# A change to a kernel

A Trainium2 kernel in raw Bass. Each change is traced through the code before it is run; then its result is given, and at the end why.

## The kernel

This version passes the check below. Parts that the changes do not touch are left out, as marked.

~~~python
from contextlib import ExitStack
import concourse.bass as bass
from concourse import mybir
F32 = mybir.dt.float32
F16 = mybir.dt.float16
I32 = mybir.dt.int32
U32 = mybir.dt.uint32
ALU = mybir.AluOpType
ACT = mybir.ActivationFunctionType
AX_X = mybir.AxisListType.X
P = 128
LN_EPS = 1e-5
RMS_EPS = 1e-8
TOP_K = 4
CAP_FACTOR = 4
class Tile:
    def __init__(self, t):
        self.t = t
        self.b = t % 2
        self.r3 = t % 3
        self.r4 = t % 4
        self.r8 = t % 8
def pipelined(n, depth, step):
    for i in range(n + depth):
        def tile_of(skew, more=0):
            return Tile(i - skew) if 0 <= i - skew < n + more else None
        step(tile_of)
def wait(eng, sem, count, most=None):
    if count > 0:
        eng.wait_ge(sem, count if most is None else min(count, most))
def build(nc, X, Wq, Wv, q_norm_w, v_norm_w, Wg, W1, W2, W3, Ws1, Ws2, Ws3, out):
    B, L, D = X.shape
    H, d = q_norm_w.shape
    E = Wg.shape[1]
    F = W1.shape[2]
    FS = Ws1.shape[1]
    T = B * L
    NT = T // P
    NTB = L // P
    KC = D // P
    FC = FS // P
    PAIRS = T * TOP_K
    CAP = CAP_FACTOR * PAIRS // E
    NJ = PAIRS // P + E
    STR = T + P
    RW = D + E + E
    DST = D + E
    ROWS = T * TOP_K
    NR = 2 * H + 1
    LAG = 3
    HG = P // d
    NP_ = H // 2
    PB = 16
    ZC = 32
    TG = 512
    NG = T // TG
    assert D == 256 and d == 16 and F == 128 and FS == 256 and E == 32
    ctx = ExitStack()
    with ctx:
        def sb(name, shape, dt=F32):
            return ctx.enter_context(nc.sbuf_tensor(name, shape, dt))
        def pb(name):
            return ctx.enter_context(nc.psum_tensor(name, [P, 512], F32))
        def sem(name):
            return ctx.enter_context(nc.semaphore(name))
        xs = nc.dram_tensor("xs", [E * STR + P, RW], F32).ap()
        ys = nc.dram_tensor("ys", [ROWS + 2 * E * P, D], F32).ap()
        x_tiles = X.rearrange("b (t p) c -> p (b t) c", p=P)
        out_tiles = out.rearrange("b (t p) c -> (b t) p c", p=P)
        xall = sb("xall", [P, NT, D])
# ... lines 71 to 73 left out
        ws13 = sb("ws13", [P, KC, 2, FS])
        ws2 = sb("ws2", [P, FC, D])
        ident = sb("ident", [P, P])
# ... lines 77 to 128 left out
        cut = [0]
        def part(width):
            cut[0] += width
            assert cut[0] <= E * D
            return arena[:, cut[0] - width:cut[0]]
# ... lines 134 to 145 left out
        sg = sb("sg", [P, FC, TG])
        gsh = sb("gsh", [P, 2, FC, TG])
# ... lines 148 to 157 left out
        parts = w13[:].rearrange("p e k n f -> p (e k n f)").rearrange("p (b k c) -> p b k c", b=PB, k=TOP_K)
# ... lines 159 to 170 left out
        stj = sb("stj", [P, 2])
        jrel = sb("jrel", [P, 2])
        ebj = sb("ebj", [P, 2])
        blk = sb("blk", [P, 2])
        ejc = sb("ejc", [P, 2])
        erow = head_mask[0:1].rearrange("p g c -> p (g c)").bitcast(I32)
        brow = w_bd[0:1, 0, :].bitcast(I32)
        pT0, pT1, pQV, pO = pb("pT0"), pb("pT1"), pb("pQV"), pb("pO")
        pS = [pb(f"pS{j}") for j in range(4)]
        names = """x_first x_second x_rest w_in wc_in wg_in ident_done consts_pool consts_dve zeros_dve wt_ps wt_done
            stats1 mean1 var1_done rstd1 nb1_done xn_done xnT_ps xnT_done qv_ps sq_done ss_done ln_done guess_done newta newtb rms_done
            qn_done v_done qT_ps qm_done qT_done state_ps state_done scores_ps masked o1_ps o_ps oT_done
            ot_ps x2_done stats2 mean2 var2_done nb2_done xr_done x2T_ps x2T_done logits_ps
            lg_done max_done nmx_done v8_done repl_done exp_done rin_done prob_done mask_done
            mcum_done rank_ps rk_done vm_done p8_done pos_done dest_done ys_zeroed
            w13_in w2_in ws_in h_ps silu_done gsh_done z_ps z_done
            cnt_ps tabs pads_known spare_stored tab_blk row_ps erow_done brow_done
            xT_ps xT_done hb_ps sge_done ge_done gT_ps gT_done y_ps y_done parts_sum half_sum summed s_copied masked_pool""".split()
        S = {n: sem(n) for n in names}
        scattered = [sem(f"scattered{b}") for b in range(8)]
        loaded = [sem(f"loaded{b}") for b in range(8)]
        y_out = [sem(f"y_out{b}") for b in range(8)]
        padded = [sem(f"padded{b}") for b in range(8)]
        parts_in = [sem(f"parts_in{b}") for b in range(PB)]
        final = [sem(f"final{b}") for b in range(2)]
        lead_a = 6
        NPRE = 2
        AHEAD = 4
        QT = TG // P
        POOL_CONSTS = 19
        DVE_CONSTS = 17
        block = ctx.enter_context(nc.Block())
        @block.sync
        def _(sp):
            sp.dma_start(xall[:, 0:4, :], x_tiles[:, 0:4, :]).then_inc(S["x_first"], 16)
            sp.dma_start(wq_in, Wq.rearrange("(k p) c -> p k c", p=P)).then_inc(S["w_in"], 16)
            sp.dma_start(wv_in, Wv.rearrange("(k p) c -> p k c", p=P)).then_inc(S["w_in"], 16)
            sp.dma_start(xall[:, 4:8, :], x_tiles[:, 4:8, :]).then_inc(S["x_second"], 16)
            for wc, w in ((wqc, q_norm_w), (wvc, v_norm_w)):
                for g in range(KC):
                    sp.dma_start(wc[:, g:g + 1], w[g * HG:(g + 1) * HG, :].rearrange("h e -> (h e)").unsqueeze(1)
                                 ).then_inc(S["wc_in"], 16)
            sp.dma_start(wg[:], Wg.rearrange("(k p) e -> p k e", p=P)).then_inc(S["wg_in"], 16)
            sp.dma_start(xall[:, 8:NT, :], x_tiles[:, 8:NT, :]).then_inc(S["x_rest"], 16)
            for n, w in enumerate((Ws1, Ws3)):
                sp.dma_start(ws13[:, :, n, :], w.rearrange("(k p) f -> p k f", p=P)).then_inc(S["ws_in"], 16)
            sp.dma_start(ws2[:], Ws2.rearrange("(k p) c -> p k c", p=P)).then_inc(S["ws_in"], 16)
            for n, w in enumerate((W1, W3)):
                for k in range(KC):
# ... lines 220 to 225 left out
            for n in range(ZC):
                sp.wait_ge(S["xr_done"], n + 1)
                sp.dma_start(ys_rows[:, n, :], zero).then_inc(S["ys_zeroed"], 16)
            sp.wait_ge(S["pads_known"], 1)
            for b in range(8):
                sp.wait_ge(scattered[b], 64 * NT // 8)
            pad_at = [sp.alloc_register(f"pad_at{n}") for n in range(4)]
            def store_pad(e):
                sp.reg_load(pad_at[e % 4], pad_i[0:1, e:e + 1])
                at = nc.s_assert_within(sp.snap(pad_at[e % 4]), 0, E * STR, skip_runtime_bounds_check_because="a place of the table")
                sp.dma_start(xs[bass.ds(at, P)], padrow[:]).then_inc(padded[e % 8], 16)
# ... lines 237 to 253 left out
            for t in range(NT + PB):
                if t >= PB:
                    sp.wait_ge(S["summed"], t - PB + 1)
                    sp.dma_start(out_tiles[t - PB], xall[:, t - PB, :]).then_inc(final[t % 2], 16)
                if t < NT:
                    sp.dma_start(parts[:, t % PB, :, :], ys_tiles[t]).then_inc(parts_in[t % PB], 16)
            for b in range(2):
                sp.wait_ge(final[b], 16 * NT // 2)
        @block.gpsimd
        def _(pool):
            def pool_wait(sem, count):
                wait(pool, sem, count)
            pool.memset(ident[:], 0.0).then_inc(S["ident_done"], 1)
            pool.wait_ge(S["ident_done"], 1)
            pool.affine_select(out=ident[:], in_=ident[:], compare_op=ALU.not_equal, fill=1.0, base=0,
                               pattern=[[-1, P]], channel_multiplier=1).then_inc(S["ident_done"], 1)
            c = [0]
            def chain(ins):
                c[0] += 1
                ins.then_inc(S["consts_pool"], 1)
                pool.wait_ge(S["consts_pool"], c[0])
            def rstd1(g):
                pool_wait(S["mean1"], 4 * g + 4)
                pool.tensor_scalar(var1[:], mv1[:, 4 * g:4 * g + 4, 1], LN_EPS, None, ALU.add).then_inc(S["var1_done"], 1)
                pool_wait(S["var1_done"], g + 1)
                pool.tensor_tensor(rs1[:, 4 * g:4 * g + 4], var1[:], minus_half[:], ALU.pow).then_inc(S["rstd1"], 1)
# ... lines 280 to 303 left out
            def scatter(a, k):
                pool.indirect_dma_start(out=xs, out_offset=bass.IndirectOffsetOnAxis(ap=posi[:, a.r8, k:k + 1], axis=0),
                                        in_=xr[:, a.r8, :], in_offset=None).then_inc(scattered[a.r8], 16)
# ... lines 307 to 325 left out
            pipelined(NT, 7, step)
            pool.wait_ge(S["ys_zeroed"], 16 * ZC)
            for j in range(NJ):
                pool.wait_ge(S["y_done"], j + 1)
                pool.indirect_dma_start(out=ys, out_offset=bass.IndirectOffsetOnAxis(ap=dst[:, j % 8:j % 8 + 1], axis=0),
                                        in_=y[:, j % 8, :], in_offset=None).then_inc(y_out[j % 8], 16)
            for t in range(NT):
                pool.wait_ge(parts_in[t % PB], 16 * (t // PB + 1))
                pool.tensor_tensor(parts[:, t % PB, 0:2, :], parts[:, t % PB, 0:2, :], parts[:, t % PB, 2:4, :], ALU.add
                                   ).then_inc(S["parts_sum"], 1)
        @block.scalar
        def _(act):
            act.preload_act_table_set("natural_log_exp_and_others")
            for k in range(KC):
                act.wait_ge(S["wt_ps"], k + 1)
                act.copy(wqv[:, k, :], (pT0, pT1)[k][:]).then_inc(S["wt_done"], 1)
            def copy_scores(a, j):
                wait(act, S["scores_ps"], 4 * a.t + j + 1)
                wait(act, S["o_ps"], a.t)
                act.copy(s_sb[:, j].rearrange("p g r l -> p (g r l)"), pS[j][:]).then_inc(S["s_copied"], 1)
            def step(tile_of):
                if (a := tile_of(0)) is not None:
# ... lines 348 to 379 left out
                if (a := tile_of(0)) is not None:
                    wait(act, S["xnT_ps"], a.t + 1)
                    wait(act, S["scores_ps"], 4 * (a.t - 2))
                    act.copy(xnT[:, a.r3], pT0[:, 0:D].rearrange("p (g m) -> p g m", g=KC)).then_inc(S["xnT_done"], 1)
                if (a := tile_of(2)) is not None:
                    copy_scores(a, 1)
                if (a := tile_of(5)) is not None:
                    wait(act, S["logits_ps"], a.t + 1)
                    wait(act, S["mask_done"], a.t - 1)
                    wait(act, S["max_done"], a.t - 1)
                    act.copy(lg[:, a.b, :], pT0[:, D:D + E]).then_inc(S["lg_done"], 1)
                if (a := tile_of(2)) is not None:
                    copy_scores(a, 0)
                if (a := tile_of(1)) is not None:
                    wait(act, S["qT_ps"], a.t + 1)
                    wait(act, S["o1_ps"], a.t)
                    act.copy(qT, pT0[:, 0:D].rearrange("p (g m) -> p g m", g=KC)).then_inc(S["qT_done"], 1)
                    wait(act, S["scores_ps"], 4 * a.t)
                    for r in range(2):
# ... lines 399 to 407 left out
                if (a := tile_of(0)) is not None:
                    wait(act, S["qv_ps"], a.t + 1)
                    wait(act, S["ss_done"], a.t)
                    act.activation(sq, pQV[:], ACT.Square, scale=float(d) ** -0.5).then_inc(S["sq_done"], 1)
                if (a := tile_of(6)) is not None:
                    wait(act, S["rank_ps"], a.t + 1)
                    wait(act, S["vm_done"], a.t)
                    act.copy(rk[:], pT0[:, D + E:D + 2 * E]).then_inc(S["rk_done"], 1)
            act.wait_ge(S["wc_in"], 64)
            pipelined(NT, 7, step)
            act.preload_act_table(ACT.Silu)
            def shared_silu(g):
                for m in range(FC):
                    wait(act, S["h_ps"], FC * g + m + 1)
                    wait(act, S["gsh_done"], FC * (g - 1) + m + 1)
                    act.activation(sg[:, m, :], pS[2 * m][:], ACT.Silu).then_inc(S["silu_done"], 1)
            for g in range(NPRE):
                shared_silu(g)
            number = [act.alloc_register(f"act_expert{n}") for n in range(4)]
            act.wait_ge(S["erow_done"], 1)
            def expert_step(tile_of):
                if (a := tile_of(0)) is not None:
                    wait(act, S["xT_ps"], a.t + 1)
                    wait(act, S["hb_ps"], a.t - 1)
                    act.copy(xgT[:, a.b], (pT0, pQV)[a.b][:, 0:D].rearrange("p (g m) -> p g m", g=KC)).then_inc(S["xT_done"], 1)
                if (a := tile_of(1)) is not None:
                    wait(act, S["hb_ps"], a.t + 1)
                    wait(act, S["ge_done"], a.t - 1)
                    act.activation(sge[:, a.b, :], pS[a.b][:, 0:F], ACT.Silu).then_inc(S["sge_done"], 1)
                if (a := tile_of(3)) is not None:
                    act.reg_load(number[a.r4], erow[0:1, a.t:a.t + 1])
                    e = nc.s_assert_within(act.snap(number[a.r4]), 0, E - 1, skip_runtime_bounds_check_because="the table holds experts 0 .. E-1 only")
                    wait(act, S["y_ps"], a.t + 1)
                    wait(act, y_out[a.r8], 16 * (a.t // 8))
                    act.copy(dst[:, a.r8:a.r8 + 1], xg[:, a.r8, bass.ds(e + DST, 1)])
                    act.activation(y[:, a.r8, :], pS[2 + a.b][:, 0:D], ACT.Copy, scale=xg[:, a.r8, bass.ds(e + D, 1)]
                                   ).then_inc(S["y_done"], 1)
            pipelined(NJ, 3, expert_step)
            for g in range(NPRE, NG):
                shared_silu(g)
        @block.tensor
        def _(pe):
            pe.wait_ge(S["w_in"], 32)
            pe.wait_ge(S["ident_done"], 2)
            for k in range(KC):
                for n, w in enumerate((wq_in, wv_in)):
                    for o in range(KC):
                        at = n * D + o * P
                        last = pe.transpose((pT0, pT1)[k][:, at:at + P], w[:, o, k * P:(k + 1) * P], ident[:])
                last.then_inc(S["wt_ps"], 1)
            pe.wait_ge(S["wt_done"], KC)
            def shared_half(g, m, n):
                wait(pe, S["gsh_done"], FC * (g - 1) + m + 1)
                for k in range(KC):
                    last = pe.matmul(pS[2 * m + n][:], ws13[:, k, n, m * P:(m + 1) * P],
                                     x2T_all[:, k, g * TG:(g + 1) * TG], start=(k == 0), stop=(k == KC - 1))
                if n == 1:
                    last.then_inc(S["h_ps"], 1)
            def shared_h(g, m):
                shared_half(g, m, 0)
                shared_half(g, m, 1)
            def shared_z(g):
                pe.wait_ge(S["gsh_done"], FC * (g + 1))
                for q in range(QT):
                    wait(pe, S["z_done"], QT * g + q - 1)
                    for m in range(FC):
                        last = pe.matmul((pQV, pO)[q % 2][:, 0:D], gsh[:, g % 2, m, q * P:(q + 1) * P], ws2[:, m, :],
                                         start=(m == 0), stop=(m == FC - 1))
                    last.then_inc(S["z_ps"], 1)
            def step(tile_of):
                if (a := tile_of(5)) is not None:
                    wait(pe, S["xr_done"], a.t + 1)
                    wait(pe, S["rk_done"], a.t - 1)
                    wait(pe, S["qm_done"], a.t + 4, NT)
                    for c in range(KC):
                        last = pe.transpose(pT0[:, c * P:(c + 1) * P], xr[:, a.r8, c * P:(c + 1) * P], ident[:])
                    last.then_inc(S["x2T_ps"], 1)
                if (a := tile_of(2)) is not None:
                    if a.t == 0:
                        pe.wait_ge(S["consts_dve"], DVE_CONSTS)
                    wait(pe, S["qm_done"], a.t + 1)
                    wait(pe, S["masked"], 2 * a.t)
                    wait(pe, S["s_copied"], 2 * a.t)
                    for g in range(KC):
                        for j in range(4):
                            last = pe.matmul(pS[j][:, g * 256:(g + 1) * 256], xnT[32 * j:32 * j + 32, a.r3, g, :],
                                             qm[32 * j:32 * j + 32, :, g, :], start=(g == 0), stop=True,
                                             skip_group_check=True)
                            if g == KC - 1:
                                last.then_inc(S["scores_ps"], 1)
                if (a := tile_of(0)) is not None:
# ... lines 499 to 501 left out
                    for g in range(KC):
                        last = pe.transpose(pT0[:, g * P:(g + 1) * P], xn[:, a.r3, g * P:(g + 1) * P], ident[:])
                    last.then_inc(S["xnT_ps"], 1)
                if (a := tile_of(3)) is not None:
                    wait(pe, S["oT_done"], a.t + 1)
                    for g in range(KC):
                        last = pe.transpose(pO[:, D + g * P:D + (g + 1) * P], oT[:, g, :], ident[:])
                    last.then_inc(S["ot_ps"], 1)
                    if a.t == NT - 1:
                        pe.wait_ge(S["ws_in"], 48)
                        pe.wait_ge(S["masked"], 2 * NT)
                        pe.wait_ge(S["s_copied"], 2 * NT)
                        shared_h(0, 0)
                if (a := tile_of(2)) is not None:
                    wait(pe, S["v_done"], a.t + 1)
                    wait(pe, S["state_done"], a.t)
                    for g in range(KC):
                        last = pe.matmul(pT1[:, g * P:(g + 1) * P], xn[:, a.r3, g * P:(g + 1) * P],
                                         vp[:, a.b, 4 * g:4 * g + 4, 0:3:2, :], start=(a.t % NTB == 0 and g == 0), stop=True,
                                         skip_group_check=True)
                    last.then_inc(S["state_ps"], 1)
                if (a := tile_of(5)) is not None:
                    if a.t == 0:
                        pe.wait_ge(S["wg_in"], 16)
                    wait(pe, S["x2T_done"], a.t + 1)
                    wait(pe, S["xnT_done"], a.t + 6, NT)
                    for k in range(KC):
                        last = pe.matmul(pT0[:, D:D + E], x2T_all[:, k, a.t * P:(a.t + 1) * P], wg[:, k, :],
                                         start=(k == 0), stop=(k == KC - 1))
                    last.then_inc(S["logits_ps"], 1)
                    if a.t == NT - 1:
                        shared_half(0, 1, 0)
                if (a := tile_of(2)) is not None:
                    wait(pe, S["qT_done"], a.t + 1)
                    wait(pe, S["state_done"], a.t)
                    wait(pe, S["x2_done"], a.t)
                    for g in range(KC):
                        last = pe.matmul(pO[:, g * P:(g + 1) * P], w_bd[:, a.b, g * P:(g + 1) * P], qT[:, g, :],
                                         start=(g == 0), stop=False, skip_group_check=True)
                    last.then_inc(S["o1_ps"], 1)
                if (a := tile_of(1)) is not None:
# ... lines 543 to 545 left out
                    for g in range(KC):
                        last = pe.transpose(pT0[:, g * P:(g + 1) * P], qn[:, a.b, g * P:(g + 1) * P], ident[:])
                    last.then_inc(S["qT_ps"], 1)
                if (a := tile_of(0)) is not None:
                    wait(pe, S["xnT_done"], a.t + 1)
                    wait(pe, S["qn_done"], a.t)
                    wait(pe, S["v_done"], a.t)
                    for k in range(KC):
                        last = pe.matmul(pQV[:], xnT[:, a.r3, k, :], wqv[:, k, :], start=(k == 0), stop=(k == KC - 1))
                    last.then_inc(S["qv_ps"], 1)
                if (a := tile_of(6)) is not None:
                    wait(pe, S["mask_done"], a.t + 1)
                    wait(pe, S["mcum_done"], a.t)
                    wait(pe, S["qm_done"], a.t + 6, NT)
                    wait(pe, S["lg_done"], a.t + 2, NT)
                    pe.matmul(pT0[:, D + E:D + 2 * E], tri16[:], mask[:, a.b, :], start=True, stop=False)
                    pe.matmul(pT0[:, D + E:D + 2 * E], ones16[:], mcum[:, a.b, :], start=False, stop=True).then_inc(S["rank_ps"], 1)
                if (a := tile_of(2)) is not None:
                    wait(pe, S["masked"], 2 * a.t + 2)
                    wait(pe, S["masked_pool"], 2 * a.t + 2)
                    for g in range(KC):
                        for r in range(2):
                            for j in range(4):
                                last = pe.matmul(pO[32 * j:32 * j + 32, g * P:(g + 1) * P],
                                                 vp[:, a.b, 4 * g + j, r:r + 2, :], s_sb[:, j, g, r, :],
                                                 start=False, stop=(r == 1), skip_group_check=True)
                    last.then_inc(S["o_ps"], 1)
            pipelined(NT, 7, step)
            pe.wait_ge(S["mcum_done"], NT)
            pe.wait_ge(S["rk_done"], NT)
            pe.matmul(pT0[:, 0:E], ones16[:], mcum[:, NT % 2, :], start=True, stop=True).then_inc(S["cnt_ps"], 1)
            pe.wait_ge(S["x2_done"], NT)
            pe.wait_ge(S["x2T_done"], NT)
            pe.wait_ge(S["v_done"], NT)
            pe.wait_ge(S["state_done"], NT)
            shared_half(0, 1, 1)
            pe.wait_ge(S["tab_blk"], 1)
            for n in range(2):
                pe.matmul(pT1[0:1, n * P:(n + 1) * P], ejc[:, n:n + 1], ident[:], start=True, stop=True)
            for n in range(2):
                last = pe.matmul(pT0[0:1, n * P:(n + 1) * P], blk[:, n:n + 1], ident[:], start=True, stop=True)
            last.then_inc(S["row_ps"], 1)
            for g in range(1, NPRE):
                for m in range(FC):
                    shared_h(g, m)
                shared_z(g - 1)
            shared_z(NPRE - 1)
            pe.wait_ge(S["erow_done"], 1)
            pe.wait_ge(S["brow_done"], 1)
            pe.wait_ge(S["w13_in"], 16 * 2 * KC)
            pe.wait_ge(S["w2_in"], 16)
            pe.wait_ge(S["gsh_done"], FC * NPRE)
            pe.wait_ge(S["z_done"], QT * NPRE)
            number = [pe.alloc_register(f"expert{n}") for n in range(4)]
            def expert_of(a):
                return nc.s_assert_within(pe.snap(number[a.r4]), 0, E - 1, skip_runtime_bounds_check_because="the table holds experts 0 .. E-1 only")
            def expert_step(tile_of):
                if (a := tile_of(0)) is not None:
                    pe.reg_load(number[a.r4], erow[0:1, a.t:a.t + 1])
                    wait(pe, loaded[a.r8], 16 * (a.t // 8 + 1))
                    wait(pe, S["xT_done"], a.t - 1)
                    for g in range(KC):
                        last = pe.transpose((pT0, pQV)[a.b][:, g * P:(g + 1) * P], xg[:, a.r8, g * P:(g + 1) * P], ident[:])
                    last.then_inc(S["xT_ps"], 1)
                if (a := tile_of(1)) is not None:
                    e = expert_of(a)
                    wait(pe, S["xT_done"], a.t + 1)
                    wait(pe, S["ge_done"], a.t - 1)
                    for k in range(KC):
                        last = pe.matmul(pS[a.b][:, 0:2 * F], xgT[:, a.b, k, :],
                                         w13[:, bass.ds(e, 1), k, :, :].rearrange("p a n f -> p (a n f)"),
                                         start=(k == 0), stop=(k == KC - 1))
                    last.then_inc(S["hb_ps"], 1)
                if (a := tile_of(2)) is not None:
                    wait(pe, S["ge_done"], a.t + 1)
                    wait(pe, S["gT_done"], a.t - 1)
                    pe.transpose((pT1, pO)[a.b][:, 0:P], ge[:, a.b, :], ident[:]).then_inc(S["gT_ps"], 1)
                if (a := tile_of(3)) is not None:
                    e = expert_of(a)
                    wait(pe, S["gT_done"], a.t + 1)
                    wait(pe, S["y_done"], a.t - 1)
                    pe.matmul(pS[2 + a.b][:, 0:D], geT[:, a.b, :],
                              w2[:, bass.ds(e, 1), :].rearrange("p a c -> p (a c)"), start=True, stop=True
                              ).then_inc(S["y_ps"], 1)
# ... lines 630 to 639 left out
        def _(dve):
            c = [0]
            def chain(ins):
                c[0] += 1
                ins.then_inc(S["consts_dve"], 1)
                dve.wait_ge(S["consts_dve"], c[0])
            def stats1(t):
                wait(dve, S["mean1"], t)
                dve.bn_stats(st[:], xall[:, t, :]).then_inc(S["stats1"], 1)
            def mean1(t):
                wait(dve, S["stats1"], t + 1)
                dve.bn_aggr(mv1[:, t, :], st[:]).then_inc(S["mean1"], 1)
            def bias1(g):
                wait(dve, S["rstd1"], g + 1)
                dve.scalar_tensor_tensor(out=nb1[:, 4 * g:4 * g + 4], in0=mv1[:, 4 * g:4 * g + 4, 0], scalar=-1.0,
                                         in1=rs1[:, 4 * g:4 * g + 4], op0=ALU.mult, op1=ALU.mult).then_inc(S["nb1_done"], 1)
            dve.memset(vp, 0.0)
            dve.memset(w_bd[:], 0.0)
# ... lines 658 to 690 left out
            def mask_scores(a, j):
                wait(dve, S["scores_ps"], 4 * a.t + j + 1)
                wait(dve, S["o_ps"], a.t)
                dve.tensor_tensor(s_sb[:, j].rearrange("p g r l -> p (g r) l"), pS[j][:].rearrange("p (n l) -> p n l", l=P),
                                  tri[:].unsqueeze(1).to_broadcast([P, 4, P]), ALU.mult).then_inc(S["masked"], 1)
            def step(tile_of):
                if (a := tile_of(1)) is not None:
# ... lines 698 to 701 left out
                if (a := tile_of(7)) is not None:
                    wait(dve, S["rk_done"], a.t + 1)
                    wait(dve, S["mask_done"], a.t + 1)
                    dve.tensor_tensor(vm[:], mask[:, a.b, :], rk[:], ALU.mult).then_inc(S["vm_done"], 1)
                    wait(dve, S["vm_done"], a.t + 1)
                    dve.max(p8[:], vm[:]).then_inc(S["p8_done"], 1)
# ... lines 708 to 715 left out
                if (a := tile_of(6)) is not None:
                    wait(dve, S["max_done"], a.t + 1)
                    wait(dve, S["exp_done"], a.t - 1)
                    dve.tensor_scalar(nmx[:, a.b:a.b + 1], m8[:, 0:1], -1.0, None, ALU.mult).then_inc(S["nmx_done"], 1)
                    dve.tensor_copy(v8[:, a.b, 0:TOP_K], m8[:, 0:TOP_K]).then_inc(S["v8_done"], 1)
                    wait(dve, S["v8_done"], a.t + 1)
                    dve.match_replace(lgr[:], v8[:, a.b, :], lg[:, a.b, :], -3.0e38).then_inc(S["repl_done"], 1)
                if (a := tile_of(1, LAG)) is not None:
# ... lines 724 to 726 left out
                    dve.scalar_tensor_tensor(out=newt[:, 0, cols], in0=ss[:, a.r4, cols], scalar=RMS_EPS, in1=guess[:, cols],
                                             op0=ALU.add, op1=ALU.mult).then_inc(S["newta"], 1)
                    wait(dve, S["newta"], a.t + 1)
                    dve.scalar_tensor_tensor(out=newt[:, 1, cols], in0=newt[:, 0, cols], scalar=-0.5, in1=guess[:, cols],
                                             op0=ALU.mult, op1=ALU.mult).then_inc(S["newtb"], 1)
                    wait(dve, S["newtb"], a.t + 1)
                    dve.scalar_tensor_tensor(out=rr[:, a.b, cols], in0=newt[:, 1, cols], scalar=1.5, in1=guess[:, cols],
                                             op0=ALU.add, op1=ALU.mult).then_inc(S["rms_done"], 1)
                if (a := tile_of(3)) is not None:
                    wait(dve, S["ot_ps"], a.t + 1)
                    dve.tensor_tensor(xall[:, a.t, :], xall[:, a.t, :], pO[:, D:2 * D], ALU.add).then_inc(S["x2_done"], 1)
                if (a := tile_of(1)) is not None:
                    wait(dve, S["rms_done"], a.t + 1)
                    wait(dve, S["qT_ps"], a.t - 1)
                    dve.tensor_tensor(qn[:, a.b, :].rearrange("p (h e) -> p h e", e=d), pQV[:, 0:D].rearrange("p (h e) -> p h e", e=d),
                                      rr[:, a.b, 0:H].unsqueeze(2).to_broadcast([P, H, d]), ALU.mult).then_inc(S["qn_done"], 1)
                    wait(dve, S["o_ps"], a.t - 1)
                    wait(dve, S["state_ps"], a.t - 1)
                    dve.tensor_tensor(vp[:, a.b, :, 0:3:2, :], pQV[:, D:2 * D].rearrange("p (n r e) -> p n r e", r=2, e=d),
                                      rr[:, a.b, H:2 * H].rearrange("p (n r) -> p n r", r=2).unsqueeze(3).to_broadcast([P, NP_, 2, d]),
                                      ALU.mult).then_inc(S["v_done"], 1)
                if (a := tile_of(3)) is not None:
                    wait(dve, S["x2_done"], a.t + 1)
                    dve.bn_stats(st2[:], xall[:, a.t, :]).then_inc(S["stats2"], 1)
                if (a := tile_of(4)) is not None:
                    wait(dve, S["rms_done"], a.t + 1 + LAG)
                    wait(dve, S["xr_done"], a.t - 1)
                    dve.scalar_tensor_tensor(out=nb2[:, a.b:a.b + 1], in0=mv2[:, a.t % 8, 0:1], scalar=-1.0,
                                             in1=rr[:, (a.t + LAG) % 2, 2 * H:NR], op0=ALU.mult, op1=ALU.mult).then_inc(S["nb2_done"], 1)
                if (a := tile_of(2)) is not None:
                    mask_scores(a, 2)
# ... lines 758 to 769 left out
                if (a := tile_of(6)) is not None:
                    wait(dve, S["rin_done"], a.t + 1)
                    dve.tensor_scalar(xr[:, a.r8, D:D + E], ex[:, a.b, :], rin[:], None, ALU.mult).then_inc(S["prob_done"], 1)
                if (a := tile_of(3)) is not None:
                    wait(dve, S["mean2"], a.t + 1)
# ... lines 775 to 780 left out
                if (a := tile_of(6)) is not None:
                    wait(dve, S["mask_done"], a.t + 1)
                    wait(dve, S["mcum_done"], a.t)
                    wait(dve, S["rank_ps"], a.t)
                    dve.tensor_tensor(mcum[:, 1 - a.b, :], mcum[:, a.b, :], mask[:, a.b, :], ALU.add
                                      ).then_inc(S["mcum_done"], 1)
                if (a := tile_of(2)) is not None:
                    wait(dve, S["state_ps"], a.t + 1)
                    wait(dve, S["o1_ps"], a.t)
                    dve.scalar_tensor_tensor(out=w_bd[:, 1 - a.b, :], in0=pT1[:, 0:D], scalar=0.0 if (a.t + 1) % NTB == 0 else 1.0,
                                             in1=head_mask[:].rearrange("p g c -> p (g c)"), op0=ALU.mult, op1=ALU.mult
                                             ).then_inc(S["state_done"], 1)
                if (n := tile_of(-lead_a)) is not None:
                    mean1(n.t)
                if (a := tile_of(0)) is not None and a.t % 4 == 2 and a.t + 2 < NT:
                    bias1((a.t + 2) // 4)
                if (a := tile_of(6)) is not None:
                    dve.tensor_tensor_scan(xr[:, a.r8, DST:DST + E], ones_f[:], mask[:, a.b, :], dst_f[:, a.t:a.t + 1],
                                           ALU.mult, ALU.add).then_inc(S["dest_done"], 1)
            pipelined(NT, 7, step)
            r = [0]
            def tab(ins):
                r[0] += 1
                ins.then_inc(S["tabs"], 1)
                dve.wait_ge(S["tabs"], r[0])
            dve.wait_ge(S["spare_stored"], 16)
            tab(dve.tensor_scalar(padrow[:, DST:DST + E], padrow[:, DST:DST + E], -float(E * P), None, ALU.add))
            dve.wait_ge(S["cnt_ps"], 1)
            tab(dve.tensor_tensor(pad_f[:], pT0[:, 0:E], ecap[:], ALU.min))
            dve.tensor_copy(pad_i[:], pad_f[:]).then_inc(S["pads_known"], 1)
            tab(dve.tensor_tensor(ntf[:], pad_f[:], ebase[:], ALU.subtract))
            tab(dve.tensor_scalar(cnt_i[:], ntf[:], 1.0, float(P - 1), ALU.max, ALU.add))
            tab(dve.tensor_scalar(nt_i[:], cnt_i[:], 7, None, ALU.logical_shift_right))
            tab(dve.tensor_copy(ntf[:], nt_i[:]))
            tab(dve.tensor_tensor_scan(endt[:], ones_f[:], ntf[:], 0.0, ALU.mult, ALU.add))
            for n in range(2):
                tab(dve.tensor_scalar(behind[:, n, :], endt[:], jc[:, n:n + 1], None, ALU.is_le))
            tab(dve.tensor_reduce(ej[:], behind[:], AX_X, ALU.add))
            tab(dve.tensor_tensor(bnt[:], behind[:], ntf[:].unsqueeze(1).to_broadcast([P, 2, E]), ALU.mult))
            tab(dve.tensor_reduce(stj[:], bnt[:], AX_X, ALU.add))
            tab(dve.tensor_tensor(jrel[:], jc[:], stj[:], ALU.subtract))
            tab(dve.tensor_scalar(jrel[:], jrel[:], float(P), None, ALU.mult))
            tab(dve.scalar_tensor_tensor(out=ebj[:], in0=ej[:], scalar=float(STR), in1=jrel[:], op0=ALU.mult, op1=ALU.add))
            tab(dve.tensor_scalar(blk[:], ebj[:], float(E * STR), None, ALU.min))
            tab(dve.scalar_tensor_tensor(out=spare[:], in0=ej[:], scalar=float(E), in1=jm[:], op0=ALU.is_ge, op1=ALU.mult))
            dve.tensor_tensor(ejc[:], ej[:], spare[:], ALU.add).then_inc(S["tab_blk"], 1)
            dve.wait_ge(S["row_ps"], 1)
            dve.tensor_copy(brow[:], pT0[0:1, 0:256]).then_inc(S["brow_done"], 1)
            dve.tensor_copy(erow[:], pT1[0:1, 0:256]).then_inc(S["erow_done"], 1)
            def shared_gate(g):
                for m in range(FC):
                    wait(dve, S["silu_done"], FC * g + m + 1)
                    wait(dve, S["z_ps"], QT * (g - 1))
                    dve.tensor_tensor(gsh[:, g % 2, m, :], sg[:, m, :], pS[2 * m + 1][:], ALU.mult).then_inc(S["gsh_done"], 1)
            def shared_add(g):
                for q in range(QT):
                    t = g * QT + q
                    wait(dve, S["z_ps"], t + 1)
                    dve.tensor_tensor(xall[:, t, :], xall[:, t, :], (pQV, pO)[q % 2][:, 0:D], ALU.add).then_inc(S["z_done"], 1)
            def parts_add(g):
                for t in range(g * QT, (g + 1) * QT):
                    wait(dve, S["parts_sum"], t + 1)
                    dve.tensor_tensor(parts[:, t % PB, 0, :], parts[:, t % PB, 0, :], parts[:, t % PB, 1, :], ALU.add
                                      ).then_inc(S["half_sum"], 1)
                for t in range(g * QT, (g + 1) * QT):
                    wait(dve, S["z_done"], t + 1)
                    wait(dve, S["half_sum"], t + 1)
                    dve.tensor_tensor(xall[:, t, :], xall[:, t, :], parts[:, t % PB, 0, :], ALU.add).then_inc(S["summed"], 1)
            dve.wait_ge(S["ys_zeroed"], 16 * ZC)
            for g in range(NPRE):
                shared_gate(g)
                if g > 0:
                    shared_add(g - 1)
            shared_add(NPRE - 1)
            def expert_step(tile_of):
                if (a := tile_of(2)) is not None:
                    wait(dve, S["gT_ps"], a.t + 1)
                    wait(dve, S["y_ps"], a.t - 1)
                    dve.tensor_copy(geT[:, a.b, :], (pT1, pO)[a.b][:, 0:P]).then_inc(S["gT_done"], 1)
                if (a := tile_of(1)) is not None:
                    wait(dve, S["sge_done"], a.t + 1)
                    wait(dve, S["gT_ps"], a.t - 1)
                    dve.tensor_tensor(ge[:, a.b, :], sge[:, a.b, :], pS[a.b][:, F:2 * F], ALU.mult).then_inc(S["ge_done"], 1)
            pipelined(NJ, 3, expert_step)
            for b in range(8):
                dve.wait_ge(y_out[b], 16 * NJ // 8)
            shared_gate(NPRE)
            for g in range(NG):
                if NPRE + 1 + g < NG:
                    shared_gate(NPRE + 1 + g)
                if NPRE + g < NG:
                    shared_add(NPRE + g)
                parts_add(g)
_INS = ["L0_attn_X", "L0_attn_Wq", "L0_attn_Wv", "L0_attn_q_norm_w", "L0_attn_v_norm_w", "L0_ffn_Wg", "L0_ffn_W1",
        "L0_ffn_W2", "L0_ffn_W3", "L0_ffn_Ws1", "L0_ffn_Ws2", "L0_ffn_Ws3"]
def kernel(**inputs):
# ... lines 877 to 882 left out
    for name in _INS:
        a = _np.ascontiguousarray(inputs[name])
        arrays[f"in_{name}"] = a
        args.append(nc.dram_tensor(f"in_{name}", a.shape, _mybir.dt.from_np(a.dtype), kind="ExternalInput").ap())
    shape = inputs["L0_attn_X"].shape
    args.append(nc.dram_tensor("out", shape, _mybir.dt.float32, kind="ExternalOutput").ap())
# ... lines 889 to 892 left out
~~~

## The check

Each version is built for the chip and then run in the instruction-level simulator with its race detector on. The run must end, and the outputs must be finite and agree with the reference within bounds. A version can fail by a data race, a semaphore race, a deadlock, NaN or inf, wrong values, a read of memory that it has not written, or a refusal by the build. The simulator fills memory that was never written with NaN and refuses most reads of bytes that still belong to an earlier tile.

## Change 1, to the kernel above

~~~diff
--- before.py
+++ after.py
@@ -177,6 +177,10 @@
         brow = w_bd[0:1, 0, :].bitcast(I32)
         pT0, pT1, pQV, pO = pb("pT0"), pb("pT1"), pb("pQV"), pb("pO")
         pS = [pb(f"pS{j}") for j in range(4)]
+        early = {(1, 0, 0): pQV, (1, 0, 1): pO, (1, 1, 0): pT1, (1, 1, 1): pS[0], (2, 0, 0): pS[2], (2, 0, 1): pS[1],
+                 (2, 1, 0): pS[3], (2, 1, 1): pT1}
+        def h_bank(g, m, n):
+            return early.get((g, m, n), pS[2 * m + n])
         names = """x_first x_second x_rest w_in wc_in wg_in ident_done consts_pool consts_dve zeros_dve wt_ps wt_done
             stats1 mean1 var1_done rstd1 nb1_done xn_done xnT_ps xnT_done qv_ps sq_done ss_done ln_done guess_done newta newtb rms_done
             qn_done v_done qT_ps qm_done qT_done state_ps state_done scores_ps masked o1_ps o_ps oT_done
@@ -194,7 +198,7 @@
         parts_in = [sem(f"parts_in{b}") for b in range(PB)]
         final = [sem(f"final{b}") for b in range(2)]
         lead_a = 6
-        NPRE = 2
+        NPRE = 3
         AHEAD = 4
         QT = TG // P
         POOL_CONSTS = 19
@@ -420,7 +424,7 @@
                 for m in range(FC):
                     wait(act, S["h_ps"], FC * g + m + 1)
                     wait(act, S["gsh_done"], FC * (g - 1) + m + 1)
-                    act.activation(sg[:, m, :], pS[2 * m][:], ACT.Silu).then_inc(S["silu_done"], 1)
+                    act.activation(sg[:, m, :], h_bank(g, m, 0)[:], ACT.Silu).then_inc(S["silu_done"], 1)
             for g in range(NPRE):
                 shared_silu(g)
             number = [act.alloc_register(f"act_expert{n}") for n in range(4)]
@@ -457,13 +461,13 @@
                 last.then_inc(S["wt_ps"], 1)
             pe.wait_ge(S["wt_done"], KC)
             def shared_half(g, m, n):
-                wait(pe, S["gsh_done"], FC * (g - 1) + m + 1)
                 for k in range(KC):
-                    last = pe.matmul(pS[2 * m + n][:], ws13[:, k, n, m * P:(m + 1) * P],
+                    last = pe.matmul(h_bank(g, m, n)[:], ws13[:, k, n, m * P:(m + 1) * P],
                                      x2T_all[:, k, g * TG:(g + 1) * TG], start=(k == 0), stop=(k == KC - 1))
                 if n == 1:
                     last.then_inc(S["h_ps"], 1)
             def shared_h(g, m):
+                pe.wait_ge(S["gsh_done"], FC * (g - 1) + m + 1)
                 shared_half(g, m, 0)
                 shared_half(g, m, 1)
             def shared_z(g):
@@ -482,6 +486,8 @@
                     for c in range(KC):
                         last = pe.transpose(pT0[:, c * P:(c + 1) * P], xr[:, a.r8, c * P:(c + 1) * P], ident[:])
                     last.then_inc(S["x2T_ps"], 1)
+                    if a.t == NT - 1:
+                        shared_half(0, 1, 1)
                 if (a := tile_of(2)) is not None:
                     if a.t == 0:
                         pe.wait_ge(S["consts_dve"], DVE_CONSTS)
@@ -508,10 +514,9 @@
                         last = pe.transpose(pO[:, D + g * P:D + (g + 1) * P], oT[:, g, :], ident[:])
                     last.then_inc(S["ot_ps"], 1)
                     if a.t == NT - 1:
-                        pe.wait_ge(S["ws_in"], 48)
                         pe.wait_ge(S["masked"], 2 * NT)
                         pe.wait_ge(S["s_copied"], 2 * NT)
-                        shared_h(0, 0)
+                        shared_half(0, 0, 0)
                 if (a := tile_of(2)) is not None:
                     wait(pe, S["v_done"], a.t + 1)
                     wait(pe, S["state_done"], a.t)
@@ -529,8 +534,13 @@
                         last = pe.matmul(pT0[:, D:D + E], x2T_all[:, k, a.t * P:(a.t + 1) * P], wg[:, k, :],
                                          start=(k == 0), stop=(k == KC - 1))
                     last.then_inc(S["logits_ps"], 1)
+                    if a.t == NT - 3:
+                        shared_half(0, 0, 1)
+                    if a.t == NT - 2:
+                        shared_half(0, 1, 0)
                     if a.t == NT - 1:
-                        shared_half(0, 1, 0)
+                        pe.wait_ge(S["x2_done"], NT)
+                        shared_half(1, 0, 1)
                 if (a := tile_of(2)) is not None:
                     wait(pe, S["qT_done"], a.t + 1)
                     wait(pe, S["state_done"], a.t)
@@ -554,6 +564,10 @@
                         last = pe.matmul(pQV[:], xnT[:, a.r3, k, :], wqv[:, k, :], start=(k == 0), stop=(k == KC - 1))
                     last.then_inc(S["qv_ps"], 1)
                 if (a := tile_of(6)) is not None:
+                    if a.t == NT - 5:
+                        pe.wait_ge(S["ws_in"], 48)
+                        pe.wait_ge(S["v_done"], NT)
+                        shared_half(1, 0, 0)
                     wait(pe, S["mask_done"], a.t + 1)
                     wait(pe, S["mcum_done"], a.t)
                     wait(pe, S["qm_done"], a.t + 6, NT)
@@ -574,22 +588,27 @@
             pe.wait_ge(S["mcum_done"], NT)
             pe.wait_ge(S["rk_done"], NT)
             pe.matmul(pT0[:, 0:E], ones16[:], mcum[:, NT % 2, :], start=True, stop=True).then_inc(S["cnt_ps"], 1)
-            pe.wait_ge(S["x2_done"], NT)
             pe.wait_ge(S["x2T_done"], NT)
-            pe.wait_ge(S["v_done"], NT)
             pe.wait_ge(S["state_done"], NT)
-            shared_half(0, 1, 1)
+            shared_half(1, 1, 0)
+            pe.wait_ge(S["silu_done"], 1)
+            shared_half(1, 1, 1)
+            pe.wait_ge(S["silu_done"], 2)
+            shared_half(2, 0, 0)
+            pe.wait_ge(S["gsh_done"], 1)
+            shared_half(2, 0, 1)
             pe.wait_ge(S["tab_blk"], 1)
             for n in range(2):
-                pe.matmul(pT1[0:1, n * P:(n + 1) * P], ejc[:, n:n + 1], ident[:], start=True, stop=True)
+                pe.matmul(pT0[0:1, D + n * P:D + (n + 1) * P], ejc[:, n:n + 1], ident[:], start=True, stop=True)
             for n in range(2):
                 last = pe.matmul(pT0[0:1, n * P:(n + 1) * P], blk[:, n:n + 1], ident[:], start=True, stop=True)
             last.then_inc(S["row_ps"], 1)
-            for g in range(1, NPRE):
-                for m in range(FC):
-                    shared_h(g, m)
-                shared_z(g - 1)
-            shared_z(NPRE - 1)
+            pe.wait_ge(S["gsh_done"], 3)
+            shared_z(0)
+            shared_half(2, 1, 0)
+            shared_z(1)
+            shared_half(2, 1, 1)
+            shared_z(2)
             pe.wait_ge(S["erow_done"], 1)
             pe.wait_ge(S["brow_done"], 1)
             pe.wait_ge(S["w13_in"], 16 * 2 * KC)
@@ -798,6 +817,27 @@
                     dve.tensor_tensor_scan(xr[:, a.r8, DST:DST + E], ones_f[:], mask[:, a.b, :], dst_f[:, a.t:a.t + 1],
                                            ALU.mult, ALU.add).then_inc(S["dest_done"], 1)
             pipelined(NT, 7, step)
+            def half_gate(g, m):
+                wait(dve, S["silu_done"], FC * g + m + 1)
+                wait(dve, S["z_ps"], QT * (g - 1))
+                dve.tensor_tensor(gsh[:, g % 2, m, :], sg[:, m, :], h_bank(g, m, 1)[:], ALU.mult).then_inc(S["gsh_done"], 1)
+            def shared_gate(g):
+                for m in range(FC):
+                    half_gate(g, m)
+            def shared_add(g):
+                for q in range(QT):
+                    t = g * QT + q
+                    wait(dve, S["z_ps"], t + 1)
+                    dve.tensor_tensor(xall[:, t, :], xall[:, t, :], (pQV, pO)[q % 2][:, 0:D], ALU.add).then_inc(S["z_done"], 1)
+            def parts_add(g):
+                for t in range(g * QT, (g + 1) * QT):
+                    wait(dve, S["parts_sum"], t + 1)
+                    dve.tensor_tensor(parts[:, t % PB, 0, :], parts[:, t % PB, 0, :], parts[:, t % PB, 1, :], ALU.add
+                                      ).then_inc(S["half_sum"], 1)
+                for t in range(g * QT, (g + 1) * QT):
+                    wait(dve, S["z_done"], t + 1)
+                    wait(dve, S["half_sum"], t + 1)
+                    dve.tensor_tensor(xall[:, t, :], xall[:, t, :], parts[:, t % PB, 0, :], ALU.add).then_inc(S["summed"], 1)
             r = [0]
             def tab(ins):
                 r[0] += 1
@@ -813,6 +853,10 @@
             tab(dve.tensor_scalar(nt_i[:], cnt_i[:], 7, None, ALU.logical_shift_right))
             tab(dve.tensor_copy(ntf[:], nt_i[:]))
             tab(dve.tensor_tensor_scan(endt[:], ones_f[:], ntf[:], 0.0, ALU.mult, ALU.add))
+            dve.wait_ge(S["ys_zeroed"], 16 * ZC)
+            half_gate(0, 0)
+            half_gate(0, 1)
+            half_gate(1, 0)
             for n in range(2):
                 tab(dve.tensor_scalar(behind[:, n, :], endt[:], jc[:, n:n + 1], None, ALU.is_le))
             tab(dve.tensor_reduce(ej[:], behind[:], AX_X, ALU.add))
@@ -826,32 +870,13 @@
             dve.tensor_tensor(ejc[:], ej[:], spare[:], ALU.add).then_inc(S["tab_blk"], 1)
             dve.wait_ge(S["row_ps"], 1)
             dve.tensor_copy(brow[:], pT0[0:1, 0:256]).then_inc(S["brow_done"], 1)
-            dve.tensor_copy(erow[:], pT1[0:1, 0:256]).then_inc(S["erow_done"], 1)
-            def shared_gate(g):
-                for m in range(FC):
-                    wait(dve, S["silu_done"], FC * g + m + 1)
-                    wait(dve, S["z_ps"], QT * (g - 1))
-                    dve.tensor_tensor(gsh[:, g % 2, m, :], sg[:, m, :], pS[2 * m + 1][:], ALU.mult).then_inc(S["gsh_done"], 1)
-            def shared_add(g):
-                for q in range(QT):
-                    t = g * QT + q
-                    wait(dve, S["z_ps"], t + 1)
-                    dve.tensor_tensor(xall[:, t, :], xall[:, t, :], (pQV, pO)[q % 2][:, 0:D], ALU.add).then_inc(S["z_done"], 1)
-            def parts_add(g):
-                for t in range(g * QT, (g + 1) * QT):
-                    wait(dve, S["parts_sum"], t + 1)
-                    dve.tensor_tensor(parts[:, t % PB, 0, :], parts[:, t % PB, 0, :], parts[:, t % PB, 1, :], ALU.add
-                                      ).then_inc(S["half_sum"], 1)
-                for t in range(g * QT, (g + 1) * QT):
-                    wait(dve, S["z_done"], t + 1)
-                    wait(dve, S["half_sum"], t + 1)
-                    dve.tensor_tensor(xall[:, t, :], xall[:, t, :], parts[:, t % PB, 0, :], ALU.add).then_inc(S["summed"], 1)
-            dve.wait_ge(S["ys_zeroed"], 16 * ZC)
-            for g in range(NPRE):
-                shared_gate(g)
-                if g > 0:
-                    shared_add(g - 1)
-            shared_add(NPRE - 1)
+            dve.tensor_copy(erow[:], pT0[0:1, 256:512]).then_inc(S["erow_done"], 1)
+            half_gate(1, 1)
+            shared_add(0)
+            half_gate(2, 0)
+            shared_add(1)
+            half_gate(2, 1)
+            shared_add(2)
             def expert_step(tile_of):
                 if (a := tile_of(2)) is not None:
                     wait(dve, S["gT_ps"], a.t + 1)
~~~

### Trace

1. The diff in order.
 - `early` and `h_bank(g, m, n)` pick a PSUM bank per half. Group 1: pQV, pO, pT1, pS[0]. Group 2: pS[2], pS[1], pS[3], pT1. Other groups keep pS[2m+n].
 - `NPRE` goes from 2 to 3.
 - ACT's silu reads `h_bank(g, m, 0)`.
 - PE: the `gsh_done` wait moves from `shared_half` to `shared_h`.
 - PE: halves are placed inside the pipeline steps; the `ws_in`, `v_done` and `x2_done` waits move.
 - PE after the pipeline: halves of groups 1 and 2, with `silu_done`/`gsh_done` waits; the ejc row goes to pT0[0:1, 256:512]; z is interleaved.
 - DVE: gate and add functions are defined earlier; three gates go between table instructions; `ys_zeroed` is waited there; erow reads pT0; three more gates and three adds follow.

2. Sizes. SP waits `xr_done` up to ZC = 32, and one increment per tile implies NT at least 32. With NT = 32, NG = 8 and NJ = 128 + 32 = 160. So group 3 exists, and `range(NPRE, NG)` is 3..7.

3. PE placement, with i the pipeline index.
 - i = 33: `tile_of(6)` gives 27 = NT-5: (1,0,0) to pQV, after `ws_in` 48 and `v_done` 32.
 - i = 34: `tile_of(3)` = 31: (0,0,0) to pS[0]. Then `tile_of(5)` = 29 = NT-3: (0,0,1) to pS[1], h_ps 1.
 - i = 35: (0,1,0) to pS[2].
 - i = 36: (0,1,1) to pS[3], h_ps 2. Then (1,0,1) to pO, h_ps 3.
 - After: (1,1,0) pT1; (1,1,1) pS[0], h_ps 4; (2,0,0) pS[2]; (2,0,1) pS[1], h_ps 5; later (2,1,0) pS[3]; (2,1,1) pT1, h_ps 6.
 The n = 1 halves keep the order (g, m), so ACT's `FC * g + m + 1` names the right pair. The n = 0 half is always issued earlier, and the Trainium skill's tensor engine page states that matmuls complete in program order.

4. Are the inputs of the early halves ready? `ws_in` is met at i = 33, ahead of every half. At i = 33 the logits step waited `x2T_done` for tile 28, i.e. 29. Groups 0 and 1 need tiles 0..7. Group 2 (tiles 8..11) comes after `x2T_done` NT. Covered.

5. Is pQV free at i = 33? Its last qv write is at i = 31. Readers: ACT's square, then DVE's qn and vp. `v_done` 32 follows the last vp read. The qn read precedes it on a strict FIFO engine, and the rms chain that both need comes after the square. DVE reaches that point at its i = 32, whose printed waits (`o_ps` 30, `state_ps` 30) are met by PE before i = 33. Neither race nor cycle.

6. Are pS[0..3] free? The last scores are issued at i = 33. At i = 34 PE waits `masked` 64 and `s_copied` 64 before (0,0,0), and the other three follow on the same queue. DVE masks half of the banks from PSUM and ACT copies the other two, so the two counts cover all four readers.

7. pO at i = 36: the last writer was the output transpose at i = 34, and its reader is DVE's `xall` add. `wait_ge(S["x2_done"], NT)` stands immediately before (1,0,1). The earlier reader of pO[:, 0:D] yields oT, which that transpose waited for. pT1: `state_done` NT precedes (1,1,0), and the w_bd update is its printed reader.

8. Bank reuse among halves, since `shared_half` lost its wait.
 - pS[0] for (1,1,1): held (0,0,0), read by silu 1; `silu_done` 1 is waited.
 - pS[2] for (2,0,0): held (0,1,0); `silu_done` 2.
 - pS[1] for (2,0,1): held (0,0,1), read by gate 1; `gsh_done` 1.
 - pS[3] for (2,1,0): held (0,1,1), read by gate 2; `gsh_done` 3 was waited.
 - pT1 for (2,1,1): held (1,1,0), read by silu 4. `shared_z(1)` waits `gsh_done` 4, and gate 4 waited silu 4.
 - pQV/pO for `shared_z(0)`: held the (1,0) pair, both consumed by gate 3; `gsh_done` 3 precedes it.
 Each reuse has its wait.

9. Rows in pT0. cnt in columns 0..31 is read by DVE in a `tab` step long before `tab_blk`. rk is settled by `rk_done` NT; lg by the `lg_done` wait in the rank step. The ejc and blk groups share a bank with start=True each, and a start clears bits, not data; neither accumulates further. Columns reach 512, one full bank. DVE reads both after `row_ps`, and the expert loop, which writes pT0 next, comes after `brow_done` and `erow_done`. The [128,1] and [128,128] operands keep legal shapes.

10. SBUF reuse. sg[:, m]: silu(1,0) waits gsh 1, silu(1,1) 2, silu(2,0) 3, silu(2,1) 4; the gates run in exactly that order. gsh slot 0 for group 2: `half_gate` waits z_ps 4, i.e. all of z(0). Slot 1 for group 3: z_ps 8. `zero` is defined in omitted lines; the `ys_zeroed` wait still precedes the first gsh write.

11. Could the interleaving hang? DVE now waits `ys_zeroed` before `tab_blk`. The printed SP zeroing loop needs only `xr_done`, and SP's `pads_known` wait comes after it and was raised earlier on DVE. Lines 220 to 225 (partly left out: kernel, step 11) sit ahead of that loop; nothing printed puts a table wait there.
 PE waits silu 1, silu 2 and gsh 1, then `tab_blk`. DVE gates 1 to 3 need silu 1, 2, 3, needing h_ps 1, 2, 3, all issued before. Then the table finishes, row_ps, erow.
 Gate 4 needs silu 4: h_ps 4 and gsh 2, available. z(0) third tile needs z_done 1; DVE's `shared_add(0)` gives it. Gate 5 needs silu 5, h_ps 5, gsh 3. z(1) needs gsh 4, with its z_done 3..6 supplied by add(0) and add(1). h_ps 6 follows z(1), then silu 6, gate 6, z(2), add(2). No cycle.

12. z bank alternation: z(1) q = 0 waits z_done 3, so the add of tile 2 has left pQV; q = 1 waits 4, freeing pO. Same arithmetic for z(2): 7 and 8.

13. Entry to the experts: PE waits `gsh_done` 6 and `z_done` 12, hence every bank's ACT and DVE reads are finished. ACT runs three silu groups first; DVE three adds. After the experts DVE does gate(3), then gate(4 + g) and add(3 + g): groups 3..7 each once. ACT likewise. PE's tail is in lines 630 to 639 (left out: kernel, step 13); `shared_h` still carries the wait, positive from group 3.

14. Weighing: no printed line leaves a reuse unordered. The riskiest new access is (1,0,0) into pQV during the draining pipeline, closed by `pe.wait_ge(S["v_done"], NT)`; next is (2,1,1) into pT1, closed by `gsh_done` 4 inside `shared_z(1)`. Residual doubt rests on omitted SP and PE tail lines. The forecast is a pass.

Verdict before the run: it passes the check (chance of passing: 86 in 100).

### Result

The version passed the check. It also gave the right result on a Trainium2 chip.

## Why change 1 passed

A near version deadlocked:

~~~text
DeadlockException: Deadlock detected!
simulate(): machine quiescent with 34 timeline(s) still parked — deadlock:
  core 0 I-11276: parked on SemWait { wait: SyncWait { sync_type: semaphore, id: 174, ant_name: Some("z_done"), wait_mode: sem_ge_imm, wait_value: Some(1), wait_reg: None }, receive_overhead_ns: 29 }
  core 0 I-19654: parked on SemWait { wait: SyncWait { sync_type: semaphore, id: 173, ant_name: Some("z_ps"), wait_mode: sem_ge_imm, wait_value: Some(4), wait_reg: None }, receive_overhead_ns: 7 }
[cut]
~~~

From that version to this one:

~~~diff
--- before.py
+++ after.py
@@ -873,8 +873,8 @@
             dve.tensor_copy(erow[:], pT0[0:1, 256:512]).then_inc(S["erow_done"], 1)
             half_gate(1, 1)
+            shared_add(0)
             half_gate(2, 0)
-            shared_add(0)
+            shared_add(1)
             half_gate(2, 1)
-            shared_add(1)
             shared_add(2)
             def expert_step(tile_of):
~~~

The riskiest place is the hand-interleaved DVE tail against `shared_z`. Two rules in the code meet there. `half_gate(2, 0)` waits `z_ps` for `QT * (g - 1)` = 4, because group 2 overwrites gsh slot 0. `shared_z(0)` waits `z_done` for `QT * g + q - 1`, which is 1 at q = 2, because pQV is reused. So z(0) cannot reach four increments before `shared_add(0)` has done its first add.

The passing version puts `shared_add(0)` before `half_gate(2, 0)`. The near version had them the other way round. Its two legible waits, `z_done` 1 and `z_ps` 4, fit PE at q = 2 and DVE in `half_gate(2, 0)`. The message names no engines and is cut, but the code leaves no other reachable pair.

The same diff moves `shared_add(1)` ahead of `half_gate(2, 1)`. That gate needs `silu_done` 6, hence `h_ps` 6, which PE issues only after `shared_z(1)`. Its q = 2 and q = 3 wait `z_done` 5 and 6, which only `shared_add(1)` supplies. That second cycle is not run separately.

Bank reuse by the halves of groups 0 to 2 holds through the `masked`, `s_copied`, `silu_done`, `gsh_done`, `v_done`, `x2_done` and `state_done` waits. The deciding rule comes from the code, and the message agrees.

The trace in hindsight. Step 11 decided it: it has z(0)'s third tile needing `z_done` 1 and takes it from `shared_add(0)`. Its list for gate 5, "silu 5, h_ps 5, gsh 3", leaves out `z_ps` 4, the very wait in the near version's message. Step 10 does record that wait, so the cycle was tested only in pieces. 

NT = 32 in step 2 is an inference, since the shapes and the `xr_done` increment are not printed. Steps 11 and 13 rest on left-out SP and PE tail lines. The pass settles those doubts for the simulator, and the reported chip run gave the right result.

To carry over. When gates, adds and matmuls that reuse banks and buffers are reordered by hand, list for each gate the full `z_ps` count it needs, and check that every add which lets PE reach that count comes earlier on the DVE queue.
